# Warm-up matmuls on the TensorEngine between the routing scatter and the expert phase

A Trainium2 kernel in raw Bass, reviewed for correctness before it was run.

## The reference

~~~python
import numpy as np
import jax
import jax.numpy as jnp
def _softmax(x, axis=-1):
    return jax.nn.softmax(x, axis=axis)
def _gelu(x):
    return jax.nn.gelu(x, approximate=True)
def _silu(x):
    return jax.nn.silu(x)
def _sigmoid(x):
    return jax.nn.sigmoid(x)
def _layernorm(x, axis=-1, eps=1e-05):
    m = jnp.mean(x, axis=axis, keepdims=True)
    v = jnp.var(x, axis=axis, keepdims=True)
    return (x - m) / jnp.sqrt(v + eps)
def _scatter_add(tgt, idx, src, axis=0):
    return tgt.at[idx].add(src)
def _segment_sum(src, seg, n):
    return jax.ops.segment_sum(src, seg, n)
kernel_name = 'mk_seq_postln_d1_jaxref_r8_65ff3b'
def setup_inputs(seed: int=0):
    np.random.seed(seed)
    _w = jnp.asarray
    def _L0_attn_setup():
        import jax, jax.numpy as jnp
        import numpy as np
        B, S, H, HS, BLK = (4, 512, 16, 128, 64)
        D = HS // H
        key = jax.random.key(seed)
        ks = jax.random.split(key, 7)
        s = np.float32(1.0 / np.sqrt(HS))
        return {'hidden_states': jax.random.normal(ks[0], (B, S, HS), jnp.float32), 'Wq': jax.random.normal(ks[1], (HS, HS), jnp.float32) * s, 'bq': jax.random.normal(ks[2], (HS,), jnp.float32) * s, 'Wk': jax.random.normal(ks[3], (HS, HS), jnp.float32) * s, 'bk': jax.random.normal(ks[4], (HS,), jnp.float32) * s, 'Wv': jax.random.normal(ks[5], (HS, HS), jnp.float32) * s, 'bv': jax.random.normal(ks[6], (HS,), jnp.float32) * s}
    _L0_attn_in = _L0_attn_setup()
    def _L0_ffn_setup():
        import jax, jax.numpy as jnp
        import numpy as np
        B, S, H, NH, E, F = (4, 128, 128, 16, 8, 512)
        D = H // NH
        EPS = 1e-05
        def _layernorm(x, g, b):
            mu = jnp.mean(x, axis=-1, keepdims=True)
            var = jnp.var(x, axis=-1, keepdims=True)
            return (x - mu) * jax.lax.rsqrt(var + EPS) * g + b
        key = jax.random.key(seed)
        ks = jax.random.split(key, 16)
        s = 0.02
        return {'x': jax.random.normal(ks[0], (B, S, H), jnp.float32), 'ln1_g': jnp.ones((H,), jnp.float32), 'ln1_b': jnp.zeros((H,), jnp.float32), 'ln2_g': jnp.ones((H,), jnp.float32), 'ln2_b': jnp.zeros((H,), jnp.float32), 'wq': jax.random.normal(ks[1], (H, H), jnp.float32) * s, 'bq': jnp.zeros((H,), jnp.float32), 'wk': jax.random.normal(ks[2], (H, H), jnp.float32) * s, 'bk': jnp.zeros((H,), jnp.float32), 'wv': jax.random.normal(ks[3], (H, H), jnp.float32) * s, 'bv': jnp.zeros((H,), jnp.float32), 'wo': jax.random.normal(ks[4], (H, H), jnp.float32) * s, 'bo': jnp.zeros((H,), jnp.float32), 'gate_w': jax.random.normal(ks[5], (H, E), jnp.float32) * s, 'gate_b': jnp.zeros((E,), jnp.float32), 'w1': jax.random.normal(ks[6], (E, H, F), jnp.float32) * s, 'b1': jnp.zeros((E, F), jnp.float32), 'w2': jax.random.normal(ks[7], (E, F, H), jnp.float32) * s, 'b2': jnp.zeros((E, H), jnp.float32)}
    _L0_ffn_in = _L0_ffn_setup()
    _d = {'L0_attn_hidden_states': _L0_attn_in['hidden_states'], 'L0_attn_Wq': _L0_attn_in['Wq'], 'L0_attn_bq': _L0_attn_in['bq'], 'L0_attn_Wk': _L0_attn_in['Wk'], 'L0_attn_bk': _L0_attn_in['bk'], 'L0_attn_Wv': _L0_attn_in['Wv'], 'L0_attn_bv': _L0_attn_in['bv'], 'L0_ffn_ln1_g': _L0_ffn_in['ln1_g'], 'L0_ffn_ln1_b': _L0_ffn_in['ln1_b'], 'L0_ffn_ln2_g': _L0_ffn_in['ln2_g'], 'L0_ffn_ln2_b': _L0_ffn_in['ln2_b'], 'L0_ffn_wq': _L0_ffn_in['wq'], 'L0_ffn_bq': _L0_ffn_in['bq'], 'L0_ffn_wk': _L0_ffn_in['wk'], 'L0_ffn_bk': _L0_ffn_in['bk'], 'L0_ffn_wv': _L0_ffn_in['wv'], 'L0_ffn_bv': _L0_ffn_in['bv'], 'L0_ffn_wo': _L0_ffn_in['wo'], 'L0_ffn_bo': _L0_ffn_in['bo'], 'L0_ffn_gate_w': _L0_ffn_in['gate_w'], 'L0_ffn_gate_b': _L0_ffn_in['gate_b'], 'L0_ffn_w1': _L0_ffn_in['w1'], 'L0_ffn_b1': _L0_ffn_in['b1'], 'L0_ffn_w2': _L0_ffn_in['w2'], 'L0_ffn_b2': _L0_ffn_in['b2']}
    _x0 = _d['L0_attn_hidden_states']
    _d['L0_attn_hidden_states'] = jax.random.normal(jax.random.fold_in(jax.random.key(seed), 1), (2, 1024, 128), dtype=_x0.dtype)
    del _x0
    return _d
def reference(L0_attn_hidden_states, L0_attn_Wq, L0_attn_bq, L0_attn_Wk, L0_attn_bk, L0_attn_Wv, L0_attn_bv, L0_ffn_ln1_g, L0_ffn_ln1_b, L0_ffn_ln2_g, L0_ffn_ln2_b, L0_ffn_wq, L0_ffn_bq, L0_ffn_wk, L0_ffn_bk, L0_ffn_wv, L0_ffn_bv, L0_ffn_wo, L0_ffn_bo, L0_ffn_gate_w, L0_ffn_gate_b, L0_ffn_w1, L0_ffn_b1, L0_ffn_w2, L0_ffn_b2):
    def _L0_attn_ref(hidden_states, Wq, bq, Wk, bk, Wv, bv):
        import jax, jax.numpy as jnp
        import numpy as np
        B, S, H, HS, BLK = (4, 512, 16, 128, 64)
        D = HS // H
        b, m, _ = hidden_states.shape
        h, d, wm = (H, D, BLK)
        wn = wm
        nb = m // wm
        scale = np.float32(1.0 / np.sqrt(d))
        def heads(x):
            return x.reshape(b, m, h, d).transpose(0, 2, 1, 3)
        q = heads(hidden_states @ Wq.T + bq)
        k = heads(hidden_states @ Wk.T + bk)
        v = heads(hidden_states @ Wv.T + bv)
        qb = q.reshape(b, h, nb, wm, d)
        kb = k.reshape(b, h, nb, wn, d)
        vb = v.reshape(b, h, nb, wn, d)
        def attend(qx, kx, vx):
            scores = jnp.einsum('bhqd,bhkd->bhqk', qx, kx) * scale
            return jnp.einsum('bhqk,bhkd->bhqd', jax.nn.softmax(scores, axis=-1), vx)
        first_ctx = attend(qb[:, :, 0], k, v)[:, :, None]
        k2 = jnp.concatenate([kb[:, :, 0], kb[:, :, 1], kb[:, :, 2], kb[:, :, -1]], axis=2)
        v2 = jnp.concatenate([vb[:, :, 0], vb[:, :, 1], vb[:, :, 2], vb[:, :, -1]], axis=2)
        second_ctx = attend(qb[:, :, 1], k2, v2)[:, :, None]
        exp_k = jnp.concatenate([kb[:, :, 1:-3], kb[:, :, 2:-2], kb[:, :, 3:-1]], axis=3)
        exp_v = jnp.concatenate([vb[:, :, 1:-3], vb[:, :, 2:-2], vb[:, :, 3:-1]], axis=3)
        mq = qb[:, :, 2:-2]
        inner = jnp.einsum('bhlqd,bhlkd->bhlqk', mq, exp_k) * scale
        first_band = jnp.einsum('bhlqd,bhkd->bhlqk', mq, kb[:, :, 0]) * scale
        last_band = jnp.einsum('bhlqd,bhkd->bhlqk', mq, kb[:, :, -1]) * scale
        band = jnp.concatenate([first_band, inner, last_band], axis=-1)
        aw = jax.nn.softmax(band, axis=-1)
        mid_ctx = jnp.einsum('bhlqk,bhlkd->bhlqd', aw[..., wn:4 * wn], exp_v)
        mid_ctx = mid_ctx + jnp.einsum('bhlqk,bhkd->bhlqd', aw[..., :wn], vb[:, :, 0])
        mid_ctx = mid_ctx + jnp.einsum('bhlqk,bhkd->bhlqd', aw[..., -wn:], vb[:, :, -1])
        k3 = jnp.concatenate([kb[:, :, 0], kb[:, :, -3], kb[:, :, -2], kb[:, :, -1]], axis=2)
        v3 = jnp.concatenate([vb[:, :, 0], vb[:, :, -3], vb[:, :, -2], vb[:, :, -1]], axis=2)
        second_last_ctx = attend(qb[:, :, -2], k3, v3)[:, :, None]
        last_ctx = attend(qb[:, :, -1], k, v)[:, :, None]
        ctx = jnp.concatenate([first_ctx, second_ctx, mid_ctx, second_last_ctx, last_ctx], axis=2)
        return ctx.reshape(b, h, m, d).transpose(0, 2, 1, 3).reshape(b, m, h * d)
    def _L0_ffn_ref(x, ln1_g, ln1_b, ln2_g, ln2_b, wq, bq, wk, bk, wv, bv, wo, bo, gate_w, gate_b, w1, b1, w2, b2):
        import jax, jax.numpy as jnp
        import numpy as np
        B, S, H, NH, E, F = (4, 128, 128, 16, 8, 512)
        D = H // NH
        EPS = 1e-05
        def _layernorm(x, g, b):
            mu = jnp.mean(x, axis=-1, keepdims=True)
            var = jnp.var(x, axis=-1, keepdims=True)
            return (x - mu) * jax.lax.rsqrt(var + EPS) * g + b
        b, s, h = x.shape
        hn = _layernorm(x, ln1_g, ln1_b)
        q = (hn @ wq + bq).reshape(b, s, NH, D).transpose(0, 2, 1, 3)
        k = (hn @ wk + bk).reshape(b, s, NH, D).transpose(0, 2, 1, 3)
        v = (hn @ wv + bv).reshape(b, s, NH, D).transpose(0, 2, 1, 3)
        scores = jnp.einsum('bhqd,bhkd->bhqk', q, k) / jnp.sqrt(jnp.float32(D))
        attn = jax.nn.softmax(scores, axis=-1)
        o = jnp.einsum('bhqk,bhkd->bhqd', attn, v)
        o = o.transpose(0, 2, 1, 3).reshape(b, s, h)
        x = x + (o @ wo + bo)
        hn2 = _layernorm(x, ln2_g, ln2_b).reshape(-1, h)
        logits = hn2 @ gate_w + gate_b
        idx = jnp.argmax(logits, axis=-1)
        mid = jax.nn.relu(jnp.einsum('th,ehf->etf', hn2, w1) + b1[:, None, :])
        y = jnp.einsum('etf,efh->eth', mid, w2) + b2[:, None, :]
        moe = y[idx, jnp.arange(hn2.shape[0])]
        return x + moe.reshape(b, s, h)
    x = L0_attn_hidden_states
    x = _layernorm(x + _L0_attn_ref(x, L0_attn_Wq, L0_attn_bq, L0_attn_Wk, L0_attn_bk, L0_attn_Wv, L0_attn_bv), axis=-1)
    x = _layernorm(x + _L0_ffn_ref(x, L0_ffn_ln1_g, L0_ffn_ln1_b, L0_ffn_ln2_g, L0_ffn_ln2_b, L0_ffn_wq, L0_ffn_bq, L0_ffn_wk, L0_ffn_bk, L0_ffn_wv, L0_ffn_bv, L0_ffn_wo, L0_ffn_bo, L0_ffn_gate_w, L0_ffn_gate_b, L0_ffn_w1, L0_ffn_b1, L0_ffn_w2, L0_ffn_b2), axis=-1)
    return x
_drawn_inputs = setup_inputs
def setup_inputs(seed=0):
    import zlib
    import numpy as np
    out = dict(_drawn_inputs(seed))
    spreads = {'L0_ffn_ln1_g': (1.0, 0.6),
     'L0_ffn_ln1_b': (0.0, 0.8),
     'L0_ffn_ln2_g': (1.0, 0.2),
     'L0_ffn_ln2_b': (0.0, 0.429),
     'L0_ffn_bq': (0.0, 0.8),
     'L0_ffn_bk': (0.0, 0.8),
     'L0_ffn_bv': (0.0, 0.514),
     'L0_ffn_bo': (0.0, 0.1),
     'L0_ffn_gate_b': (0.0, 0.1),
     'L0_ffn_b1': (0.0, 0.532),
     'L0_ffn_b2': (0.0, 0.1)}
    factors = {'L0_attn_bq': 4.509,
     'L0_attn_bk': 8.0,
     'L0_ffn_wq': 8.0,
     'L0_ffn_wk': 8.0,
     'L0_ffn_wv': 7.449,
     'L0_ffn_wo': 3.544}
    for name, (base, spread) in spreads.items():
        noise = np.random.default_rng([zlib.crc32(name.encode()), seed]).standard_normal(out[name].shape)
        drawn = base * np.exp(spread * noise) if base else spread * noise
        out[name] = jnp.asarray(drawn.astype(out[name].dtype))
    for name, factor in factors.items():
        out[name] = (out[name] * factor).astype(out[name].dtype)
    return out
~~~

## The kernel before

This version passed the check below.

Parts that the change does not touch are left out, as marked.

~~~python
from contextlib import ExitStack
from itertools import zip_longest
import numpy as np
import concourse.bass as bass
from concourse import mybir
ALU = mybir.AluOpType
ACT = mybir.ActivationFunctionType
AX_X = mybir.AxisListType.X
F32 = mybir.dt.float32
I32 = mybir.dt.int32
BF16 = mybir.dt.bfloat16
P = 128
B, SEQ, HS = 2, 1024, 128
H, D = 16, 8
BLK = 64
TT = SEQ // P
G = B * TT
E, F = 8, 512
FC = F // P
PAIRS = H // 2
UNITS = B * PAIRS
SLOTS = G + E - 1
ROW = 2 * HS + 1
GATED = HS + E
NHT, NYB, NYT = 4, 3, 12
BEHIND = 5
STAGED = 13
CHUNKS = [(i, min(i + 4, SLOTS)) for i in range(0, SLOTS, 4)]
SUM_CHUNKS = [(i, min(i + 8, SLOTS)) for i in range(0, SLOTS, 8)]
NORM_GROUPS = [(0, 4), (4, 8), (8, 12), (12, 16), (16, 20), (20, 22), (22, 23)]
W2_AT = F
WEXP = F + FC * HS
FAR = 4096
SCALE = float(np.float32(1.0 / np.sqrt(D)))
EPS = 1e-5
ROOT_STEPS = 3
NQ = 4
ROWS6 = 6 * D
ROWS9 = ROWS6 + 3
NSLOT = 6
Q_HI, Q_MID, Q_LO = (0, 1, 2), (3, 4), (5,)
K_HI, K_MID, K_LO = (0, 3, 5), (1, 4), (2,)
NR, NE = 2, 3
RING = 8
ALL, LOW, UPP = (0, P), (0, BLK), (BLK, P)
# ... lines 46 to 55 left out
def full_layer():
    L = Layer()
# ... lines 58 to 66 left out
def block_layer():
    L = Layer()
# ... lines 69 to 141 left out
QKV_STEPS = [("XT", 0, 0), ("XT", 1, 2)] + \
# ... lines 143 to 146 left out
FIRST_STEPS = [("XT", 0, 0), ("XT", 1, 1)] + \
    [("PJQ", (w, half), 2 + 1.7 * i) for i, (w, half) in enumerate(((1, 0), (0, 0), (1, 1), (0, 1)))] + \
    [("PJV", 0, 11), ("PJV", 1, 12)]
NORM_STEPS = [("RES", 0, 0), ("RES", 1, 1)] + [("SUM", (0, i), 2 + i) for i in range(TT // 2)] + [("ROOT", 0, 6)] + \
    [("SCALE", (0, i), 9 + i) for i in range(TT // 2)]
NORM_LATE = [("SCALE", (1, i), 2 * i) for i in range(TT // 2)] + [("FBO", 0, 9), ("FBO", 1, 11)]
POST_STEPS = [("CT", 0, 0), ("CT", 1, 2), ("WO", 0, 4), ("WO", 1, 6)] + \
    [("SUM", (0, i), 8 + i) for i in range(TT // 2)] + [("ROOT", 0, 12)] + \
    [("SCALE", (0, i), 17 + i) for i in range(TT // 2)] + [("SUMS", 0, 15), ("SUMS", 1, 16)]
ROUTE_STEPS = [("ARG", 0, 0), ("CNT", 0, 4), ("SCAT", 0, 6)]
UNIT_LEN = (9.0, 19.2)
LEAD = 7.0
START = 17.0
def between(steps, li, b, t0, pace=1.0):
    return [(t0 + pace * t, 9, kind, li, b, k) for kind, k, t in steps]
def plan(layers):
# ... lines 163 to 172 left out
    for v in range(2 * UNITS):
        li, u = divmod(v, UNITS)
        L = layers[li]
# ... lines 176 to 219 left out
BY_DVE = ("MAX", "OT", "PJV", "WO", "FOLD", "CNT")
BY_ACT = ("MT", "XT", "CT", "PJQ")
# ... lines 222 to 233 left out
def build(nc, x, Wq, bq, Wk, bk, Wv, bv, ln1_g, ln1_b, ln2_g, ln2_b, fwq, fbq, fwk, fbk, fwv, fbv, fwo, fbo,
          gate_w, gate_b, w1, b1, w2, b2, out):
    LAYERS = [mark_ends(block_layer()), mark_ends(full_layer())]
    ACTS = plan(LAYERS)
    DRING, ARING = ring_tables(ACTS, LAYERS)
    with ExitStack() as ctx:
        def sb(name, shape, dt=F32):
            return ctx.enter_context(nc.sbuf_tensor(name, shape, dt))
        def pb(name, shape, dt=F32):
            return ctx.enter_context(nc.psum_tensor(name, shape, dt))
        def sem(name):
            return ctx.enter_context(nc.semaphore(name))
        X = sb("X", [P, G, HS])
        X1 = sb("X1", [P, G, HS])
        CTX = sb("CTX", [P, TT, B, H * D])
        XT = sb("XT", [P, G * P])
        HN2 = sb("HN2", [P, G, ROW])
        VST = sb("VST", [P, TT, B, H * D])
        QS = sb("QS", [P, B, NSLOT, 2, SEQ], BF16)
        QKT = sb("QKT", [P, NQ, 2, SEQ], BF16)
        TQ = [sb(f"TQ{i}", [P, 512]) for i in range(4)]
        WRAW = sb("WRAW", [P, 3, HS])
        WQKV = sb("WQKV", [P, 3 * HS])
        WF = sb("WF", [P, 3 * HS + E])
        BQK = sb("BQK", [P, 2, 2])
        BV = sb("BV", [P, 2, HS])
        WO = sb("WO", [P, GATED])
        GW = sb("GW", [P, E])
        GWG = sb("GWG", [P, E])
        GB = sb("GB", [P, E])
        FBR = sb("FBR", [P, HS])
        GC = sb("GC", [P, 2])
        GC2 = sb("GC2", [P, 3])
        B1R = sb("B1R", [E * FC, P])
        WOT = sb("WOT", [P, HS])
# ... lines 269 to 273 left out
        PIDX = sb("PIDX", [P, 1])
        RATIO = sb("RATIO", [P, TT])
        IDF = sb("IDF", [P, P])
        IDB = sb("IDB", [P, P], BF16)
        VB = [sb(f"VB{i}", [P, 3, TT, 2, 32]) for i in range(2)]
        PR = sb("PR", [P, RING, 2, 512])
        NM = [sb(f"NM{i}", [P, 2, TT]) for i in range(2)]
        NRM = [sb(f"NRM{i}", [P, 2, TT]) for i in range(2)]
        MS = [sb(f"MS{i}", [P, 6 * TT], BF16) for i in range(2)]
        MT = [sb(f"MT{i}", [6 * TT, P], BF16) for i in range(2)]
        OS = sb("OS", [P, 512])
        RS = sb("RS", [P, 32])
        ST = sb("ST", [P, G, 6])
        MV = sb("MV", [P, G, 2])
        VE = sb("VE", [P, G])
        SD = sb("SD", [P, G])
        RD = sb("RD", [P, G])
        NMR = sb("NMR", [P, G])
        ZL = sb("ZL", [P, G, E])
        LG = sb("LG", [P, TT, E])
        LE = sb("LE", [P, TT, E])
        LM = sb("LM", [P, TT])
        OH = sb("OH", [P, TT + 1, E], BF16)
        RANK = sb("RANK", [P, E])
        PREF = sb("PREF", [P, TT, E])
        PAST = sb("PAST", [P, TT, E])
        CMP8 = sb("CMP8", [P, E, E])
        LESS = sb("LESS", [P, E, E])
        TL = [sb(f"TL{i}", [P, E]) for i in range(B)]
        S128 = [sb(f"S128{i}", [P, E]) for i in range(B)]
        HOLE = sb("HOLE", [P, E])
        FILL = sb("FILL", [P, E])
        FRESH = sb("FRESH", [P, E])
        OVER = sb("OVER", [P, E])
        ENDS = sb("ENDS", [P, 2 * E])
        POSF = sb("POSF", [P, G])
        POS = sb("POS", [P, G], mybir.dt.uint32)
        EJF = sb("EJF", [P, SLOTS])
        EJT = sb("EJT", [P, SLOTS])
        EJ = sb("EJ", [P, SLOTS], mybir.dt.int32)
        B1S = sb("B1S", [P, SLOTS, FC])
        JC = sb("JC", [P, SLOTS])
        KC = sb("KC", [P, G])
        TRI = sb("TRI", [P, P], BF16)
        ONESB = sb("ONESB", [P, P], BF16)
        ONES = sb("ONES", [P, P])
        ZERO = sb("ZERO", [P, ROW])
        free = QS[:].rearrange("p b s w t -> p (b s w t)").bitcast(F32)
        WA = free[:, 0:E * WEXP].rearrange("p (e w) -> p e w", e=E)
        RSB = free[:, E * WEXP:E * WEXP + SLOTS * (HS + 1)].rearrange("p (s n) -> p s n", n=HS + 1)
        XSB = QKT[:].rearrange("p i w t -> p (i w t)").bitcast(F32)[:, 0:SLOTS * HS].rearrange("p (s n) -> p s n", n=HS)
        work = PR[:].rearrange("p a h q -> p (a h q)")
        XST = work[:, 0:SLOTS * P]
        o = SLOTS * P
        HT = [work[:, o + i * F:o + (i + 1) * F] for i in range(NHT)]
        o += NHT * F
        YT = [work[:, o + i * HS:o + (i + 1) * HS] for i in range(NYT)]
        o += NYT * HS
        CMP = work[:, o:o + SLOTS * 2 * E].rearrange("p (s e) -> p s e", e=2 * E)
        o += SLOTS * 2 * E
        OHJ = work[:, o:o + SLOTS * E].rearrange("p (s e) -> p s e", e=E)
# ... lines 335 to 339 left out
        IDS = sb("IDS", [P, SLOTS], mybir.dt.uint32)
        XS = nc.dram_tensor("sorted_rows", (SLOTS * P, ROW), F32).ap()
        EX = [pb(f"EX{i}", [P, 512]) for i in range(NE)]
        RB = [pb(f"RB{i}", [P, 1024]) for i in range(NR)]
        PO = pb("PO", [P, 512])
        YB = [EX[i][:, 0:HS] for i in range(NYB)]
        TB = [RB[i][:, k * 512:(k + 1) * 512] for i in range(NR) for k in range(2)]
# ... lines 347 to 360 left out
        s_pos = sem("s_pos"); s_zero = sem("s_zero"); s_zeroed = sem("s_zeroed")
        s_tri = sem("s_tri"); s_jc = sem("s_jc"); s_we = sem("s_we"); s_scat = sem("s_scat")
        s_gate = sem("s_gate"); s_fold = sem("s_fold"); s_rows = sem("s_rows"); s_ratio = sem("s_ratio")
        s_fbo = sem("s_fbo"); s_sums = sem("s_sums"); s_b2 = sem("s_b2"); s_b2r = sem("s_b2r"); s_b2s = sem("s_b2s"); s_less = sem("s_less")
# ... lines 365 to 370 left out
        NX = [len(L.exp_steps) for L in LAYERS]
        NAV = [len(L.av_groups) for L in LAYERS]
        NKD = [len(L.kinds) for L in LAYERS]
        LAST_MAX = [(len(L.max_acts) - 1, 1) for L in LAYERS]
        LAST_EXP = [(len(L.exp_steps) - 1, 0) for L in LAYERS]
        def before(per, v):
            return per[0] * min(v, UNITS) + per[1] * max(v - UNITS, 0)
        NSP = [4, 8]
# ... lines 379 to 419 left out
        def _(sp):
# ... lines 421 to 430 left out
            for i, v in enumerate((bq, bk, fbq, fbk)):
                sp.dma_start(BQK[:, i // 2, i % 2:i % 2 + 1], v.unsqueeze(1)).then_inc((s_b0, s_b)[i // 2], 16)
            for i, v in enumerate((bv, fbv)):
                sp.dma_start(BV[:, i, :], v.partition_broadcast(P)).then_inc(s_b, 16)
# ... lines 435 to 441 left out
            for i, v in enumerate((ln2_g, ln2_b, fbo)):
                sp.dma_start(GC2[:, i:i + 1], v.unsqueeze(1)).then_inc(s_small, 16)
            for i, v in enumerate((ln1_g, ln1_b)):
                sp.dma_start(GC[:, i:i + 1], v.unsqueeze(1)).then_inc(s_small, 16)
            sp.dma_start(B1R[:], b1.rearrange("e (c f) -> (e c) f", f=P)).then_inc(s_small, 16)
            sp.dma_start(B2R[:], b2.rearrange("e n -> (e n)").unsqueeze(0)).then_inc(s_b2r, 16)
            def load_expert(e, first):
                if first:
# ... lines 450 to 453 left out
            def do(kind, li, u, k):
                v = UNITS * li + u
                if kind == "LOAD":
# ... lines 457 to 473 left out
                    if v >= 2 * UNITS - 6:
                        sp.wait_ge(s_load[NQ - 1], 32 * (UNITS + PAIRS) // NQ)
                        load_expert(v - (2 * UNITS - 6), True)
                    if 2 <= v - UNITS < 2 + len(CHUNKS):
                        c0, c1 = CHUNKS[v - UNITS - 2]
                        sp.wait_ge(s_zero, 1)
                        sp.dma_start(XS[c0 * P:c1 * P, :].rearrange("(s p) n -> p s n", p=P),
                                     ZERO[:].unsqueeze(1).broadcast_to([P, c1 - c0, ROW])).then_inc(s_zeroed, 16)
                if kind == "MT":
                    wait_out(sp, (kind, li, u, k))
# ... lines 484 to 499 left out
            for e in range(6, E):
                load_expert(e, True)
                load_expert(e, False)
            sp.wait_ge(s_scat, 16 * G)
            for i, (c0, c1) in enumerate(CHUNKS):
                sp.dma_start(XSB[:, c0:c1, :],
# ... lines 506 to 513 left out
        def _(pool):
# ... lines 515 to 534 left out
            nc.gpsimd.memset(ONES[:], 1.0).then_inc(s_tri, 1)
            nc.gpsimd.memset(ONESB[:], 1.0).then_inc(s_tri, 1)
            nc.gpsimd.memset(TRI[:], 1.0).then_inc(s_tri, 1)
            nc.gpsimd.memset(LESS[:], 0.0).then_inc(s_less, 1)
            pool.wait_ge(s_less, 1)
            for e in range(1, E):
                nc.gpsimd.memset(LESS[:, e, 0:e], float(P)).then_inc(s_less, 1)
            pool.wait_ge(s_tri, 3)
            nc.gpsimd.affine_select(out=TRI[:], in_=TRI[:], compare_op=ALU.is_gt, fill=0.0, base=0,
                                    pattern=[[1, P]], channel_multiplier=-1).then_inc(s_tri, 1)
            for j in range(SLOTS):
# ... lines 546 to 548 left out
            def do(kind, li, u, k):
                v = UNITS * li + u
                if kind == "PJQ" and (li, u) == (0, 0):
                    w, half = k
                    pool.wait_ge(s_hi, piece(li, u, k) + 1)
                    slots = (Q_HI, K_HI)[w]
                    nc.gpsimd.tensor_copy(extra(u, w, slots, half), part(u, w, slots[0], half).unsqueeze(1)
                                          .broadcast_to([P, 2, 512])).then_inc(s_first, 1)
                if kind in ("P1", "P2", "P3", "P4"):
                    w, half = k
# ... lines 559 to 572 left out
                    if kind == "P4":
                        nc.gpsimd.tensor_copy(extra(u, w, hi, half), part(u, w, hi[0], half).unsqueeze(1)
                                              .broadcast_to([P, 2, 512])).then_inc(s_split4, 1)
                        nc.gpsimd.tensor_copy(part(u, w, mid[1], half), part(u, w, mid[0], half)).then_inc(s_split4, 1)
                if kind == "FOLD" and k == 0:
# ... lines 578 to 610 left out
                if kind == "FBO":
                    pool.wait_ge(s_norm, 2 * TT * (u + 1))
                    if k == 0:
                        wait_out(pool, ("PJV", 1, u, 1))
                        wait_out(pool, ("FOLD", 1, 0, 2))
                        zb = ZL[:, u * TT:(u + 1) * TT, :]
                        nc.gpsimd.tensor_tensor(zb, zb, FB8[:].unsqueeze(1).broadcast_to([P, TT, E]),
                                                ALU.add).then_inc(s_fbo, 1)
                    xb = X1[:, u * TT + 4 * k:u * TT + 4 * k + 4, :]
                    nc.gpsimd.tensor_tensor(xb, xb, FBR[:].unsqueeze(1).broadcast_to([P, 4, HS]),
                                            ALU.add).then_inc(s_fbo, 1)
                if kind == "SUMS":
# ... lines 623 to 626 left out
                if kind == "SCAT":
# ... lines 628 to 632 left out
                    for g in range(u * TT, (u + 1) * TT):
                        if u == 0:
                            wait_out(pool, ("EXP", 1, UNITS - 1, (2 * g + 1, 0)))
                        pool.indirect_dma_start(out=XS, out_offset=bass.IndirectOffsetOnAxis(ap=POS[:, g:g + 1], axis=0),
                                                in_=HN2[:, g, :], in_offset=None).then_inc(s_scat, 16)
                if kind == "B2" and k < 5:
                    if k == 0:
                        pool.wait_ge(s_b2r, 16)
                        ins = nc.gpsimd.tensor_tensor(B2R[:].rearrange("p (e n) -> p e n", e=E),
                                                      B2R[:].rearrange("p (e n) -> p e n", e=E),
                                                      FBR[0:1, :].unsqueeze(1).broadcast_to([1, E, HS]), ALU.subtract)
                    elif k == 1:
                        ins = nc.gpsimd.tensor_copy(B2P[0][:], B2R[:])
# ... lines 646 to 692 left out
        def _(act):
# ... lines 694 to 697 left out
            def do(kind, li, u, k):
                v = UNITS * li + u
                if kind == "EXP" and not scaled[0]:
# ... lines 701 to 703 left out
                    nc.scalar.mul(WF[:, 0:HS], WF[:, 0:HS], SCALE).then_inc(s_wready, 1)
                    scaled[0] = True
                if kind in ("XT", "CT"):
                    ps = bank((kind, li, u, k))
# ... lines 708 to 774 left out
            for n in range(STAGED):
                e = act.value_load(EJ[0:1, n:n + 1], min_val=0, max_val=E - 1)
                nc.scalar.copy(W1S[n].unsqueeze(1), WA[:, bass.ds(e, 1), 0:F]).then_inc(s_wc, 1)
            sorted_columns(0)
            act.wait_ge(s_b1, 1)
            for n in range(SLOTS):
                act.wait_ge(s_h, n + 1)
                wait(act, s_y, n - NHT + 1)
                for f in range(FC):
                    nc.scalar.activation(HT[n % NHT][:, f * P:(f + 1) * P], TB[n % NHT][:, f * P:(f + 1) * P], ACT.Relu,
                                         bias=B1S[:, n, f:f + 1]).then_inc(s_hte, 1)
                if n % 4 == 0 and n // 4 + 1 < len(CHUNKS):
                    sorted_columns(n // 4 + 1)
        @block.vector
        def _(dve):
# ... lines 790 to 811 left out
            def tiles_of(count, tl, s):
                link(nc.vector.tensor_tensor(CMP8[:], count.unsqueeze(2).broadcast_to([P, E, TT]),
                                             KC[:, 0:TT].unsqueeze(1).broadcast_to([P, E, TT]), ALU.is_gt))
                link(nc.vector.tensor_reduce(tl, CMP8[:], AX_X, ALU.add))
                link(nc.vector.tensor_tensor(CMP8[:], tl.unsqueeze(1).broadcast_to([P, E, E]), LESS[:], ALU.mult))
                link(nc.vector.tensor_reduce(s, CMP8[:], AX_X, ALU.add))
            def per_tile(x):
                return x.unsqueeze(1).broadcast_to([P, TT, E])
            def do(kind, li, u, k):
                v = UNITS * li + u
# ... lines 822 to 835 left out
                if kind == "PJV":
# ... lines 837 to 844 left out
                    ins = nc.vector.tensor_tensor(VST[:, 4 * k:4 * k + 4, u, :], cells[:, :, 0:HS],
                                                  BV[:, li:li + 1, :].broadcast_to([P, 4, HS]), ALU.add)
                    if li == 1:
                        dve.wait_ge(s_ratio, 2 * (u + 1))
                        ins = nc.vector.tensor_tensor(ZL[:, u * TT + 4 * k:u * TT + 4 * k + 4, :], cells[:, :, HS:GATED],
                                                      RATIO[:, 4 * k:4 * k + 4].unsqueeze(2).broadcast_to([P, 4, E]),
                                                      ALU.mult)
                    ins.then_inc(s_dread, 1)
# ... lines 853 to 907 left out
                if kind == "ARG":
# ... lines 909 to 914 left out
                    link(nc.vector.tensor_tensor(LG[:], ZL[:, u * TT:(u + 1) * TT, :],
                                                 RD[:, 0:TT].unsqueeze(2).broadcast_to([P, TT, E]), ALU.mult))
                    link(nc.vector.tensor_tensor(LG[:], LG[:], per_tile(GB[:]), ALU.add))
                    link(nc.vector.tensor_reduce(LM[:], LG[:], AX_X, ALU.max))
                    link(nc.vector.tensor_tensor(LE[:], LG[:], LM[:].unsqueeze(2).broadcast_to([P, TT, E]), ALU.is_ge))
                    link(nc.vector.tensor_tensor(LE[:], LE[:], rank, ALU.mult))
                    link(nc.vector.tensor_reduce(LM[:], LE[:], AX_X, ALU.max))
                    nc.vector.tensor_tensor(OH[:, 0:TT, :], LE[:], LM[:].unsqueeze(2).broadcast_to([P, TT, E]),
                                            ALU.is_equal).then_inc(s_oh, 1)
                if kind == "CNT":
# ... lines 925 to 948 left out
                    if u == 0:
                        link(nc.vector.scalar_tensor_tensor(FRESH[:], ENDS[:, E - 1:E].broadcast_to([P, E]), float(P),
                                                            HOLE[:], ALU.mult, ALU.subtract))
                        link(nc.vector.tensor_tensor(FRESH[:], FRESH[:], FILL[:], ALU.subtract))
                if kind == "MAX":
# ... lines 954 to 961 left out
                    nc.vector.tensor_reduce(NM[v % 2][:, h, tiles[0]:tiles[-1] + 1], ps, AX_X, ALU.max,
                                            negate=True).then_inc(s_dread, 1)
                if kind == "OT":
                    pair = UNITS // 2 * li + u
# ... lines 966 to 973 left out
                    nc.vector.tensor_tensor(CTX[:, :, b, 4 * p * D:4 * (p + 1) * D].rearrange("p t (r d) -> p t r d", d=D),
                                            cells[:, :, 0:D].rearrange("p (t r) d -> p t r d", r=4),
                                            RS[:].rearrange("p (t r) -> p t r", r=4).unsqueeze(3).broadcast_to([P, TT, 4, D]),
                                            ALU.mult).then_inc(s_dread, 1)
            for act_ in ACTS:
                do(*act_)
            link(nc.vector.scalar_tensor_tensor(ENDS[:, E:2 * E], S128[1][:], 1.0 / P, TL[1][:], ALU.mult, ALU.add))
            link(nc.vector.tensor_scalar(ENDS[:, E:2 * E], ENDS[:, E:2 * E], ENDS[:, E - 1:E], None, ALU.add))
            link(nc.vector.tensor_tensor(CMP, ENDS[:].unsqueeze(1).broadcast_to([P, SLOTS, 2 * E]),
                                         JC[:].unsqueeze(2).broadcast_to([P, SLOTS, 2 * E]), ALU.is_le))
            link(nc.vector.tensor_reduce(EJF[:], CMP, AX_X, ALU.add))
            link(nc.vector.tensor_scalar(EJT[:], EJF[:], float(E), float(-E), ALU.is_ge, ALU.mult))
            link(nc.vector.tensor_tensor(EJF[:], EJF[:], EJT[:], ALU.add))
            link(nc.vector.tensor_scalar(EJF[:], EJF[:], float(E - 1), None, ALU.min))
            nc.vector.tensor_copy(EJ[:], EJF[:]).then_inc(s_ej, 1)
            link(nc.vector.tensor_tensor(OHJ, EJF[:].unsqueeze(2).broadcast_to([P, SLOTS, E]),
                                         JC[:, 0:E].unsqueeze(1).broadcast_to([P, SLOTS, E]), ALU.is_equal))
            link(nc.vector.tensor_tensor(B1X, OHJ.unsqueeze(2).broadcast_to([P, SLOTS, FC, E]),
                                         B1C[:].rearrange("p (e c) -> p c e", e=E).unsqueeze(1)
                                         .broadcast_to([P, SLOTS, FC, E]), ALU.mult))
            nc.vector.tensor_reduce(B1S[:], B1X, AX_X, ALU.add).then_inc(s_b1, 1)
            dve.wait_ge(s_ej, 1)
# ... lines 996 to 998 left out
            for n in range(STAGED, SLOTS):
                e = dve.value_load(EJ[0:1, n:n + 1], min_val=0, max_val=E - 1)
                nc.vector.tensor_copy(W1S[n].unsqueeze(1), WA[:, bass.ds(e, 1), 0:F]).then_inc(s_wc1, 1)
            for g0, g1 in NORM_GROUPS:
                for n in range(g0, g1):
# ... lines 1004 to 1024 left out
        def _(pe):
# ... lines 1026 to 1039 left out
                line = QKT[64 * h:64 * h + rows, v % NQ, w, :]
                if n == 1:
                    return line[:, c0:c0 + width]
                cells = line.rearrange("r (c q) -> r c q", q=width)
                i, by = c0 // width, apart // width
                return cells[:, i:i + by * (n - 1) + 1:by, :]
            def spread(ps, of):
                return ps if of[1] == 1 else ps.rearrange("p (c q) -> p c q", c=of[1])
            def do(kind, li, u, k):
                v = UNITS * li + u
                if kind == "XT":
                    if li == 0:
                        pe.wait_ge(s_x[u], 16 * 5)
                    else:
                        pe.wait_ge(s_norm, 2 * TT * u + 4 * k + 4)
                    src = X[:] if li == 0 else HN2[:, :, 0:HS]
                    ps = claim((kind, li, u, k))
                    for t in range(4):
                        ins = pe.transpose(ps[:, t * P:(t + 1) * P], src[:, u * TT + 4 * k + t, :], IDF[:])
                    ins.then_inc(filling((kind, li, u, k)), 1)
                if kind in ("PJQ", "PJV"):
                    if (li, u) == (0, 0):
                        pe.wait_ge(s_wready, 2)
                    if (li, u) == (1, 0):
                        pe.wait_ge(s_wready, 4)
                        wait_out(pe, ("FOLD", 1, 0, 1))
                    W = (WQKV, WF)[li]
                    half = k[1] if kind == "PJQ" else k
                    wait_out(pe, ("XT", li, u, half))
                    ps = claim((kind, li, u, k))
                    g0 = u * TT + 4 * half
                    if kind == "PJQ":
                        ins = pe.matmul(ps[:, 0:512], W[:, k[0] * HS:(k[0] + 1) * HS], XT[:, g0 * P:(g0 + 4) * P],
                                        start=True, stop=True)
                    else:
                        n = HS if li == 0 else GATED
                        for t in range(4):
                            c = t * (P if li == 0 else 2 * P)
                            ins = pe.matmul(ps[:, c:c + n], XT[:, (g0 + t) * P:(g0 + t + 1) * P],
                                            W[:, 2 * HS:2 * HS + n], start=True, stop=True)
                    ins.then_inc(filling((kind, li, u, k)), 1)
                if kind == "FOLD":
                    pe.wait_ge(s_wready, 3)
                    ps = claim((kind, li, u, k))
                    if k == 0:
                        for w in range(2):
                            pe.matmul(ps[:, w:w + 1], WF[:, w * HS:(w + 1) * HS], GC[:, 1:2], start=True, stop=True)
                        ins = pe.matmul(ps[:, P:2 * P], GC[:, 1:2].broadcast_to([P, P]), WF[:, 2 * HS:3 * HS],
                                        start=True, stop=True)
                    if k == 1:
                        pe.wait_ge(s_gate, 1)
                        pe.wait_ge(s_tri, 4)
                        pe.transpose(ps[:, 0:HS], WO[:, 0:HS], IDF[:])
                        pe.transpose(ps[:, HS:HS + E * FC], B1R[:], IDF[0:E * FC, 0:E * FC])
                        pe.matmul(ps[:, 160:160 + E], ONES[:], GWG[:], start=True, stop=True)
                        ins = pe.matmul(ps[:, 176:177], TRI[:], ONESB[:, 0:1], start=True, stop=True)
                    if k == 2:
                        wait_out(pe, (kind, li, u, 1))
                        gwc = WF[:, 3 * HS:3 * HS + E]
                        pe.matmul(ps[:, 0:E], WOT[:], gwc, start=True, stop=True)
                        pe.matmul(ps[:, E:2 * E], GC2[:, 2:3].broadcast_to([P, P]), gwc, start=True, stop=True)
                        ins = pe.matmul(ps[:, 2 * E:3 * E], GC2[:, 1:2].broadcast_to([P, P]), GW[:], start=True, stop=True)
                    ins.then_inc(s_dfill, 1)
                if kind == "CT":
                    wait_out(pe, ("OT", 1, PAIRS // 2 * (u + 1) - 1, 0))
                    ps = claim((kind, li, u, k))
                    for t in range(4):
                        ins = pe.transpose(ps[:, t * P:(t + 1) * P], CTX[:, 4 * k + t, u, :], IDF[:])
                    ins.then_inc(filling((kind, li, u, k)), 1)
                if kind == "WO":
                    wait_out(pe, ("CT", li, u, k))
                    wait_out(pe, ("FOLD", 1, 0, 2))
                    ps = claim((kind, li, u, k))
                    for t in range(4):
                        g = u * TT + 4 * k + t
                        ins = pe.matmul(ps[:, 2 * t * P:2 * t * P + GATED], XT[:, g * P:(g + 1) * P], WO[:],
                                        start=True, stop=True)
                    ins.then_inc(filling((kind, li, u, k)), 1)
                if kind == "CNT":
                    pe.wait_ge(s_oh, u + 1)
                    ps = claim((kind, li, u, k))
                    oh, n = OH[:].rearrange("p t e -> p (t e)"), (TT + 1) * E
                    pe.matmul(ps[:, 0:n], TRI[:], oh, start=True, stop=False, skip_group_check=True)
                    for t in range(1, TT + 1):
                        ins = pe.matmul(ps[:, t * E:n], ONESB[:], oh[:, 0:n - t * E], start=False, stop=t == TT,
                                        skip_group_check=True)
                    ins.then_inc(s_dfill, 1)
                if kind == "AV":
                    L = LAYERS[li]
                    gr = L.av_groups[k]
                    if k == 0:
                        pe.wait_ge(s_v, before(NKD, v + 1))
                        if v % 2 == 0:
                            wait(pe, s_oe, v // 2)
                    wait_out(pe, ("EXP", li, u, (gr["last"], 0)))
                    for h, a, e, (c0, cn), kd, t, o, first, final in gr["mms"]:
                        r = 64 * a + 32 * h
                        sums = PO[r:r + 32, o:o + cn]
                        of = PR[:, (before(NX, v) + e) % RING, h, :]
                        if li == 0:
                            of = of[:, c0:c0 + cn]
                        else:
                            of = of.rearrange("p (c q) -> p c q", q=P)[:, c0 // P::2, :]
                            sums = sums.rearrange("p (c q) -> p c q", q=P)
                        ins = pe.matmul(sums, VB[v % 2][:, L.kinds.index(kd), t, h, :], of,
                                        start=first and v % 2 == 0, stop=final and v % 2 == 1,
                                        skip_group_check=True, tile_position=(0, r))
                    ins.then_inc(s_av, 1)
                if kind == "MT":
                    pe.wait_ge(s_split, before(NSP, v) + 4 * (k + 1))
                    ps = claim((kind, li, u, k))
                    n = 6 * TT // (1 + li)
                    pe.transpose(ps[:].bitcast(BF16)[0:n, 0:P], MS[v % 2][:, n * k:n * (k + 1)], IDB[:]).then_inc(s_afill, 1)
                if kind == "OT":
                    pe.wait_ge(s_oe, UNITS // 2 * li + u + 1)
                    ps = claim((kind, li, u, k))
                    for c in range(4):
                        ins = pe.transpose(ps[:, c * P:(c + 1) * P], OS[:, c * P:(c + 1) * P], IDF[:])
                    ins.then_inc(s_dfill, 1)
            def scores(mx, ex):
                mms, xms = [], []
                if mx:
                    _, li, u, (m, h) = mx
                    v = UNITS * li + u
                    if (m, h) == (0, 0):
                        pe.wait_ge(s_load[v % NQ], 32 * (v // NQ + 1))
                    mms = LAYERS[li].max_acts[m]["mms"]
                    if (li, u) == (1, 0):
                        mms = halves(mms)
                if ex:
                    _, xli, xu, (j, xh) = ex
                    xv = UNITS * xli + xu
                    if xh == 1 and j in (0, TT // 2)[:1 + xli]:
                        i, used = rows_of(xv, 2 * j // TT)
                        pe.wait_ge(s_mrow[i], 32 * (used + 1))
                    xms = [(e, i, mm) for e in LAYERS[xli].exp_acts[j]
                           for i, mm in enumerate(LAYERS[xli].exp_steps[e]["mms"])]
                for i in range(max(len(mms), len(xms))):
                    if i < len(mms):
                        ps = claim(mx) if i == 0 else bank(mx)
                        (r0, r1), c, (l0, ln), of = mms[i]
                        ins = pe.matmul(spread(ps[r0:r1, c:c + of[1] * of[3]], of), columns(v, h, 0, ROWS6, (l0, 1, 0, ln)),
                                        columns(v, h, 1, ROWS6, of), start=True, stop=True)
                        if i == len(mms) - 1:
                            ins.then_inc(s_dfill, 1)
                    if i < len(xms):
                        e, n, ((r0, r1), c, (l0, ln), of) = xms[i]
                        key = ("EXP", xli, xu, (e, xh))
                        ps = claim(key) if n == 0 else bank(key)
                        ins = pe.matmul(spread(ps[r0:r1, c:c + of[1] * of[3]], of), columns(xv, xh, 1, ROWS9, (l0, 1, 0, ln)),
                                        columns(xv, xh, 0, ROWS9, of), start=True, stop=True)
                        if i == len(xms) - 1 or xms[i + 1][0] != e:
                            ins.then_inc(s_afill, 1)
            for i, act_ in enumerate(ACTS):
                kinds = [a[0] for a in ACTS[max(i - 1, 0):i + 2]]
                if act_[0] == "MAX":
                    scores(act_, ACTS[i + 1] if kinds[-1] == "EXP" and i + 1 < len(ACTS) else None)
                elif act_[0] == "EXP":
                    if kinds[0] != "MAX":
                        scores(None, act_)
                else:
                    do(*act_)
            def columns_of(q):
                c0, c1 = CHUNKS[q]
                pe.wait_ge(s_xs[q], 16)
                wait(pe, s_xte, q)
                for t in range(c0, c1):
                    ins = pe.transpose(PO[:, (t - c0) * P:(t - c0 + 1) * P], XSB[:, t, :], IDF[:])
                ins.then_inc(s_xt, 1)
            def up(n):
                pe.wait_ge(s_xte, n // 4 + 1)
                if n < STAGED:
                    pe.wait_ge(s_wc, n + 1)
                else:
                    pe.wait_ge(s_wc1, n - STAGED + 1)
                wait(pe, s_hte, (n - NHT + 1) * FC)
                for f in range(FC):
                    ins = pe.matmul(TB[n % NHT][:, f * P:(f + 1) * P], W1S[n][:, f * P:(f + 1) * P],
                                    XST[:, n * P:(n + 1) * P], start=True, stop=True)
                ins.then_inc(s_h, 1)
            def down(n, e):
                pe.wait_ge(s_hte, (n + 1) * FC)
                wait(pe, s_ye, n - NYB + 1)
                for f in range(FC):
                    pe.matmul(YB[n % NYB], HT[n % NHT][:, f * P:(f + 1) * P],
                              WA[:, bass.ds(e, 1), W2_AT + f * HS:W2_AT + (f + 1) * HS],
                              start=(f == 0), stop=False)
                pe.matmul(YB[n % NYB], ONESB[0:3, :], B2S[:].rearrange("r (e n) -> r e n", e=E)[:, bass.ds(e, 1), :],
                          start=False, stop=True).then_inc(s_y, 1)
            pe.wait_ge(s_aread, len(ARING))
            pe.wait_ge(s_dread, len(DRING))
            pe.wait_ge(s_oe, UNITS)
            pe.wait_ge(s_we, 16 * 2 * E)
            pe.wait_ge(s_ej, 1)
            pe.wait_ge(s_b2s, 16 * 3)
            columns_of(0)
            expert = []
            for n in range(SLOTS + 2):
                if n < SLOTS:
                    expert.append(pe.value_load(EJ[0:1, n:n + 1], min_val=0, max_val=E - 1))
                    up(n)
                    if n % 4 == 1 and n // 4 + 1 < len(CHUNKS):
                        columns_of(n // 4 + 1)
                if n > 1:
                    down(n - 2, expert[n - 2])
_INS = ['hidden_states', 'Wq', 'bq', 'Wk', 'bk', 'Wv', 'bv']
_FFN = ['ln1_g', 'ln1_b', 'ln2_g', 'ln2_b', 'wq', 'bq', 'wk', 'bk', 'wv', 'bv', 'wo', 'bo', 'gate_w', 'gate_b',
        'w1', 'b1', 'w2', 'b2']
_NAMES = ['L0_attn_' + n for n in _INS] + ['L0_ffn_' + n for n in _FFN]
def kernel(**inputs):
    import numpy as _np
    import concourse.bacc as _bacc
    from concourse import mybir as _mybir
    from concourse.bass_utils import run_bass_kernel_spmd as _run
    nc = _bacc.Bacc("TRN2", target_bir_lowering=False, num_devices=1)
    arrays, args = {}, []
    for name in _NAMES:
        a = _np.ascontiguousarray(inputs[name])
        arrays[f"in_{name}_dram"] = a
        args.append(nc.dram_tensor(f"in_{name}_dram", a.shape, _mybir.dt.from_np(a.dtype), kind="ExternalInput").ap())
    args.append(nc.dram_tensor("out_0_dram", (B, SEQ, HS), F32, kind="ExternalOutput").ap())
    build(nc, *args)
    r = _run(nc, [arrays], core_ids=[0])
    return r.results[0]["out_0_dram"]
~~~

## The change

The TensorEngine is idle while the sorted rows are scattered to DRAM and read back, so its clock gate falls to half rate before the expert matmuls begin. The change holds the engine until most of the scatter has completed, `16 * (G - 4)` on `s_scat`. It then issues fourteen 512-column bf16 matmuls on constants into `TB[0]`. Their result is discarded, and the first expert matmul overwrites the bank, so the expert phase starts with a warm array and unchanged arithmetic.

~~~diff
--- before.py
+++ after.py
@@ -1231,8 +1231,11 @@
             pe.wait_ge(s_oe, UNITS)
             pe.wait_ge(s_we, 16 * 2 * E)
             pe.wait_ge(s_ej, 1)
             pe.wait_ge(s_b2s, 16 * 3)
+            pe.wait_ge(s_scat, 16 * (G - 4))
+            for i in range(14):
+                pe.matmul(TB[0], TRI[:], ONESB[:].unsqueeze(1).broadcast_to([P, 4, P]), start=True, stop=True)
             columns_of(0)
             expert = []
             for n in range(SLOTS + 2):
                 if n < SLOTS:
~~~

## The check

The check is the build for the chip, then a run in the instruction-level simulator with its race detector on. The run must end, and the outputs must be finite and agree with the reference within bounds. The ways it can end:

A. it passes
B. a data race: two accesses to the same memory (SBUF, PSUM or DRAM) that nothing orders, a PSUM bank conflict among them
C. a semaphore race: a wait that different increments can meet, or an increment or clear that is not ordered with a wait and can change what the wait sees
D. deadlock or hang: instructions wait on each other for ever, whether the build finds the cycle, the simulator stops, or the run times out
E. NaN or inf turns up in an output or on the way
F. wrong values: finite, but they differ from the reference by more than the check allows
G. a read of memory that was never written or still holds another tile's data, or an access out of bounds
H. the build refuses the kernel: no space, an operand or instruction that the hardware rules do not allow, or a check of the builder such as low-precision accumulation
I. the chip stops the program with an error

## The review, before the run

The change adds one wait and fourteen matmuls to the TensorEngine stream, just before `columns_of(0)`. It touches `TB[0]`, `TRI`, `ONESB` and `s_scat`.

**`TB[0]`, earlier users.** `TB[0]` is `RB[0][:, 0:512]`, one fp32 bank of the score ring. The engine has already passed `pe.wait_ge(s_aread, len(ARING))` and `pe.wait_ge(s_dread, len(DRING))`, so every ring read by ScalarE and VectorE is finished. Safe.

**`TB[0]`, later users.** `up(0)` writes the bank with `start=True`. Its `wait(pe, s_hte, (n - NHT + 1) * FC)` asks for -12, so it holds nothing. The writer is the same engine, and matmuls complete in program order. ScalarE reads the bank only after `act.wait_ge(s_h, n + 1)`, and the last matmul of `up(0)` makes that increment. `columns_of` writes `PO` and `down` writes `EX`, both other tensors. Safe.

**Accumulation.** Each warm-up matmul has `start=True, stop=True`, so no group stays open, and `up(0)` writes with `start=True` itself, so no stale written-bit matters to it. Safe.

**Operands.** `TRI` and `ONESB` are bf16 [128, 128]. The engine waited `s_tri` to 4 in `FOLD` and used both in `CNT`. No shown line rewrites either one. No NaN or unwritten read follows.

**Shapes.** The moving operand is [128, 4, 128] with a zero step and the output is [128, 512]. That is 512 columns, exactly one bank. The output is not rearranged to three dimensions as `spread` does for scores. However, `down` already passes a [128, 1, 128] moving operand against a 2-D `YB` in the version that passed, so an exact rank match is not required. A small build risk remains.

**Deadlock.** `columns_of(0)` waits on `s_xs[0]`, and that load follows `sp.wait_ge(s_scat, 16 * G)`. The new threshold of 192 is therefore implied by a wait the engine already needed. No scatter depends on anything the engine issues after this point. Safe.

**Values.** Nothing reads the warm-up product. Fourteen cold matmuls of 512 columns take about 6 µs, enough to cross the warm-up window.

**`s_scat`.** This is the place that deserves the least trust. Its increments come from `indirect_dma_start(...).then_inc(s_scat, 16)`, sixteen DMAs: eight for `u == 0` and eight for `u == 1`. The total is 256. The only other shown wait is `sp.wait_ge(s_scat, 16 * G)`, which is the total and can be met in only one way.

The new wait is for 16 * 12 = 192. The shown loop for `u == 1` issues its eight scatters with no wait on `s_scat` between them. Even if all eight of the first batch have landed (128), the remaining 64 can come from any four of the last eight. It can also come from 8 units out of each of the eight. Nothing makes the twelfth DMA issued the twelfth to complete.

The Trainium skill's page "DMA: Bandwidth & Descriptors" says that completion is not first-in first-out for one issuing engine. It also says that DMAs in flight on a shared semaphore let a wait pass on a later DMA's partial increments. Different increments can therefore meet this wait.

The rest of the kernel avoids this pattern. Chunk loads have one semaphore each in `s_xs[q]`. Input loads use `s_x[u]`, and biases are split over `(s_b0, s_b)`. Query loads rotate over `s_load[v % NQ]`. `s_we` and `s_b2s` are awaited at 16 * 2 * E and 16 * 3, which look like their totals.

The wait is only for pacing, and no data depends on it, since `columns_of(0)` behind it has its own wait on `s_xs[0]`, so a wrong number cannot result. A race detector that judges the semaphore itself does not need a data conflict: an intermediate threshold over unordered DMA increments is enough. The change passes only if the detector treats the Pool queue's DMAs as ordered, or ignores waits that protect no data.

Chances: A 0.22, B 0.03, C 0.66, D 0.01, E 0.01, F 0.01, G 0.01, H 0.04, I 0.01.

Forecast: C

## The result

The version failed with a semaphore race.

~~~text
SemaphoreRace: PE (I-14072) waits for semaphore $148 s_scat >= 192, which can be met by Pool (I-1329) (incremented it to 16), Pool (I-1333) (incremented it to 32), Pool (I-1337) (incremented it to 48), Pool (I-1341) (incremented it to 64), Pool (I-1345) (incremented it to 80), Pool (I-1349) (incremented it to 96), Pool (I-1353) (incremented it to 112), Pool (I-1357) (incremented it to 128), Pool (I-1369) (incremented it to 144), Pool (I-1372) (incremented it to 160), Pool (I-1375) (incremented it to 176), Pool (I-1378) (incremented it to 192) and also by Pool (I-1345) (incremented it to 80), Pool (I-1349) (incremented it to 96), Pool (I-1353) (incremented it to 112), Pool (I-1357) (incremented it to 128), Pool (I-1369) (incremented it to 144), Pool (I-1372) (incremented it to 160), Pool (I-1375) (incremented it to 176), Pool (I-1378) (incremented it to 192), Pool (I-1381) (incremented it to 208), Pool (I-1384) (incremented it to 224), Pool (I-1387) (incremented it to 240), Pool (I-1390) (incremented it to 256): on hardware the wait may pass after either.
~~~

## The repair

A later version passed the same check. Against the failing version:

~~~diff
--- before.py
+++ after.py
@@ -1226,19 +1226,19 @@
                               start=(f == 0), stop=False)
                 pe.matmul(YB[n % NYB], ONESB[0:3, :], B2S[:].rearrange("r (e n) -> r e n", e=E)[:, bass.ds(e, 1), :],
                           start=False, stop=True).then_inc(s_y, 1)
             pe.wait_ge(s_aread, len(ARING))
             pe.wait_ge(s_dread, len(DRING))
             pe.wait_ge(s_oe, UNITS)
             pe.wait_ge(s_we, 16 * 2 * E)
             pe.wait_ge(s_ej, 1)
             pe.wait_ge(s_b2s, 16 * 3)
-            pe.wait_ge(s_scat, 16 * (G - 4))
+            pe.wait_ge(s_wc, STAGED - 2)
             for i in range(14):
                 pe.matmul(TB[0], TRI[:], ONESB[:].unsqueeze(1).broadcast_to([P, 4, P]), start=True, stop=True)
             columns_of(0)
             expert = []
             for n in range(SLOTS + 2):
                 if n < SLOTS:
                     expert.append(pe.value_load(EJ[0:1, n:n + 1], min_val=0, max_val=E - 1))
                     up(n)
                     if n % 4 == 1 and n // 4 + 1 < len(CHUNKS):
~~~

## Why

The fault is one line: `pe.wait_ge(s_scat, 16 * (G - 4))`. `G` is `B * TT`, which is 2 × 8 = 16, so the threshold is 16 × 12 = 192.

The increments come from the `SCAT` loop, `for g in range(u * TT, (u + 1) * TT)`. Its `indirect_dma_start` ends in `.then_inc(s_scat, 16)`. The loop runs for `u == 0` and `u == 1`, so sixteen DMAs take the semaphore to 256. The tool's labels match this count: eight increments to 16 through 128, then eight to 144 through 256.

A threshold of 192 asks for twelve of the sixteen. The tool names two such sets. The first is the twelve issued first, those that take the count to 16 through 192. The second leaves out the four issued first (trips g = 0 to 3) and uses the four issued last, those listed at 208 to 256. Both sets sum to 12 × 16 = 192. The Pool queue issues the DMAs in order, but their completions raise the semaphore, and nothing puts those completions in issue order. The wait therefore does not say which rows have landed.

The second set also shows that the detector did not take trips g = 0 to 3 as finished before the `u == 1` scatters. If lines 628 to 632, which are left out, hold a wait, it did not order these DMAs in the detector's view.

`sp.wait_ge(s_scat, 16 * G)` uses the same semaphore and was in the version that passed. It asks for 256, the sum of all sixteen, so only one set can meet it. The semaphore being shared is therefore not enough; the intermediate threshold on unordered increments is what fails.

No data depends on the new wait. The warm-up matmuls read `TRI` and `ONESB`, which the scatter does not write, and `columns_of(0)` has its own `pe.wait_ge(s_xs[q], 16)`. The detector objected although the wait protects no data.

The repair replaces that line with `pe.wait_ge(s_wc, STAGED - 2)`, a threshold of 13 − 2 = 11. The shown increments of `s_wc` come from `nc.scalar.copy(W1S[n].unsqueeze(1), ...).then_inc(s_wc, 1)`, thirteen copies on ScalarE. Those run in order on one engine, so only the first eleven can make the value 11. The kernel already relied on this: `up(n)` holds `pe.wait_ge(s_wc, n + 1)`, which is the same value 11 at n = 10, and that code was in the version that passed.

The new wait closes no cycle in the shown lines. The copies stand before `sorted_columns(0)` in ScalarE's stream. Nothing shown makes them wait for what TensorE issues after the new line.

This is a cure and not a silencing. The ambiguous wait is gone, and its pacing purpose has moved to an event with a fixed order. The fourteen matmuls, their shapes and their use of `TB[0]` are unchanged in the repaired version, which passed, so they had no part in the failure.

Waiting for the full `16 * G` on the TensorEngine should also leave only one way to meet the wait, at the price of a later start (not run). The runs do not settle whether the warm-up gains any time. They also do not settle whether the detector models partial increments of a single DMA; the message counts only whole steps of 16.

## On a chip

Wrong values are not to be expected on a chip: the code shows that the wait only times matmuls on constants, whose product `up(0)` overwrites, and that the sorted rows are guarded by `s_xs`. The start of the warm-up could move with the completion order, since the Trainium skill's page "DMA: Bandwidth & Descriptors" says that DMAs from one issuing engine do not complete first-in first-out. No chip run is shown.

## The review in hindsight

The review forecast the right letter and named the right line. The deciding step was to compare the threshold with the total: sixteen DMAs of 16 make 256, the existing wait asks for 256, and the new one asks for 192. Its sentence "Nothing makes the twelfth DMA issued the twelfth to complete" is the tool's finding in other words.

It also closed two more visible suspects, the reuse of `TB[0]` and the constant operands, and left only a small build risk on the broadcast shape. The repair bears this out, because the same fourteen matmuls passed unchanged.

Its first worked example let the first eight scatters land and varied only the last eight. The tool's alternative goes further and leaves out the four issued first. This was no error, since the review wrote "Even if" and went on to the general statement. It also held that a race detector which judges the semaphore itself "does not need a data conflict", and the message bears that out.

## What to carry to other kernels

When a wait is added on a semaphore that several DMAs raise, add up all the increments and compare the sum with the threshold. A threshold below the total of DMAs that may be in flight together can be met by different subsets, and here the check refused it although the wait protects no data. For a pacing point part of the way through, use a semaphore raised in order by one compute engine, as the repair does with `s_wc`.
